# A change to a kernel

A Trainium2 kernel in raw Bass. Each change is traced through the code before it is run; then its result is given, and at the end why.

## The inputs

From the reference program:

~~~python
kernel_name = 'mk_metaformer_d2_conv_nhwc96_3df3f2'
~~~

The reference program's inputs, by name, type and shape:

~~~text
x: float32 [32, 56, 56, 96]
L0_conv_w_f: float32 [96, 195]
L0_conv_b_f: float32 [195]
L0_conv_w_ft: float32 [96, 99]
L0_conv_b_ft: float32 [99]
L0_conv_k_sp0: float32 [3, 3, 1, 96]
L0_conv_k_sp1: float32 [5, 5, 1, 96]
L0_conv_k_t0: float32 [3, 1, 96]
L0_conv_k_t1: float32 [5, 1, 96]
L0_conv_w_h: float32 [96, 96]
L0_conv_b_h: float32 [96]
L0_conv_w_ht: float32 [96, 96]
L0_conv_b_ht: float32 [96]
L0_conv_w_proj: float32 [96, 96]
L0_conv_b_proj: float32 [96]
L0_ffn_W1: float32 [384, 96]
L0_ffn_b1: float32 [384]
L0_ffn_W2: float32 [96, 384]
L0_ffn_b2: float32 [96]
L1_conv_kernel: float32 [5, 5, 96]
L1_conv_alpha: float32 [1, 1]
L1_conv_bias: float32 [1, 1]
L1_ffn_W1: float32 [384, 96]
L1_ffn_b1: float32 [384]
L1_ffn_W2: float32 [96, 384]
L1_ffn_b2: float32 [96]
~~~

## The kernel

This version passes the check below. Parts that the changes do not touch are left out, as marked.

~~~python
from contextlib import ExitStack
import concourse.bass as bass
from concourse import mybir
ALU = mybir.AluOpType
ACT = mybir.ActivationFunctionType
AX = mybir.AxisListType
F32 = mybir.dt.float32
F16 = mybir.dt.float16
FP8 = mybir.dt.float8e5
C = 96
T = 8
VIDEOS = 4
W = 56
ROW_PAIRS = W // 2
POS = 2 * W
TOK = T * POS
HALF = TOK // 2
TP = 128
TPOS = TP // T
TT = POS // TPOS
# ... lines 21 to 32 stand in the diff
    def straight(k):
        body(k, k % unroll, lambda s: 0 <= k + s < count)
    first = (count - lead) % unroll
    for k in range(-lead, first):
        straight(k)
    with eng.Fori(0, (count - lead) // unroll) as turn:
        for i in range(unroll):
            body(unroll * turn + (first + i), (first + i) % unroll, lambda s: True)
    for k in range(count - lead, count):
        straight(k)
def metaformer(nc, x, w_f, b_f, w_ft, b_ft, k_sp0, k_sp1, k_t0, k_t1, w_h, b_h, w_ht, b_ht,
# ... lines 44 to 50 stand in the diff
    out_rows = out.rearrange("(v t) (k r) w c -> v k (r w) t c", t=T, r=2)
    cursor = [nc.sbuf_base + (-nc.sbuf_base) % 64]
    def place(name, shape, dt):
        size = {F32: 4, F16: 2, FP8: 1}[dt]
        for d in shape[1:]:
            size *= d
        t = nc.alloc_sbuf_tensor_at(name, shape, dt, offset=cursor[0])
        cursor[0] += size + (-size) % 32
        return t
    spat = place("spat", [POS, T, ROW_PAIRS, CG], F32)
    second = place("second", [TP, T * ROW_PAIRS * C], F32)
    temp = second[:, 0:TT * ROW_PAIRS * CG].rearrange("p (k c) -> p k c", c=CG)
# ... lines 63 to 67 left out
    wproj = place("wproj", [C + 1, C], F32)
    ident = place("ident", [TP, TP], F32)
    tmean = place("tmean", [TP, TP], F32)
# ... lines 71 to 82 left out
    norm_base = cursor[0]
    xc = place("xc", [POS, 2, T, C], F32)
    xn = place("xn", [POS, 2, T, C], F32)
    phase_base = cursor[0]
    p_w1 = [place(f"p_w1{i}", [128, HB, C], F32) for i in range(2)]
    p_w2 = [place(f"p_w2{i}", [C, HID], F32) for i in range(2)]
    p_b1 = [place(f"p_b1{i}", [128, HB], F32) for i in range(2)]
# ... lines 90 to 97 stand in the diff
    spare = TT * ROW_PAIRS * CG
    a_q = second[0:C, spare:spare + 2 * TOK].rearrange("c (u n) -> c u n", u=2)
    end = [cursor[0]]
    cursor[0] = norm_base
    b_wt = place("b_wt", [TP, DEEP, 2, TP], F32)
    b_w0 = place("b_w0", [POS, DEEP, KC], F32)
    b_w1 = place("b_w1", [POS, DEEP, KC], F32)
    NT, NS = TT * ROW_PAIRS, T * ROW_PAIRS
    g1t = place("g1t", [TP, 2, NT], F32)
    g2t = place("g2t", [TP, 2, NT], F32)
    g3t = place("g3t", [TP, 2, NT], F32)
    p1t = place("p1t", [TP, 2, NT], F32)
    p2t = place("p2t", [TP, NT], F32)
    p3t = place("p3t", [TP, NT], F32)
    acct = place("acct", [TP, 2, NT], F32)
# ... lines 113 to 119 left out
    end.append(cursor[0])
    cursor[0] = norm_base
    c_s = place("c_s", [POS, T, CG], F32)
    c_t = place("c_t", [TP, TT, C], F32)
    c_q = second[0:C, spare:spare + 2 * TOK].rearrange("c (u n) -> c u n", u=2)
# ... lines 125 to 127 left out
    c_qm = place("c_qm", [C, HALF], F32)
    c_prod = place("c_prod", [C + 1, TOK], F32)
    c_wh = place("c_wh", [CG + 1, T, C], F32)
    end.append(cursor[0])
    cursor[0] = phase_base
    f_xT = place("f_xT", [C, TOK], FP8)
    f_h16 = place("f_h16", [128, 2, HB, HALF], F16)
    f_h8 = place("f_h8", [128, 2, HB, HALF], FP8)
# ... lines 136 to 138 left out
    d_xc, d_sq = f_out[:, 0], f_out[:, 1]
    end.append(cursor[0])
    assert max(end) <= nc.sbuf_usable_end, (end, nc.sbuf_usable_end)
    with ExitStack() as ctx:
# ... lines 143 to 148 stand in the diff
            def __init__(self, p, slot=0):
                self.slot = slot
                self.summed = sem(p + "_summed")
                self.centred = sem(p + "_centred")
# ... lines 153 to 157 left out
        nA, nD = Norm("a"), Norm("d", 2)
        nF = [Norm("f0"), Norm("f1")]
        a_x_in = [sem(f"a_x_in{u}") for u in range(2)]
        a_tr = sem("a_transposed")
        a_xT_ready = sem("a_xT_ready")
        a_q_mm, a_s_mm, a_t_mm = sem("a_q_mm"), sem("a_s_mm"), sem("a_t_mm")
        a_q_out, a_s_out, a_t_out = sem("a_q_out"), sem("a_s_out"), sem("a_t_out")
        a_q_stored = [sem(f"a_q_stored{u}") for u in range(2)]
        a_ones = sem("a_ones_row")
# ... lines 167 to 170 left out
        b_g1t, b_g1s, b_g2t, b_g2s, b_g3t = (sem(n) for n in ("b_g1t", "b_g1s", "b_g2t", "b_g2s", "b_g3t"))
        b_sum = sem("b_frame_sums")
        b_p1s, b_p2s, b_outs = (sem(n) for n in ("b_p1s", "b_p2s", "b_s_done"))
# ... lines 174 to 180 stand in the diff
        c_ms, c_mt, c_qm_done, c_prod_done, c_proj, c_out = (sem(n) for n in ("c_mod_s", "c_mod_t", "c_q_mod_s", "c_product", "c_projected", "c_out"))
        c_ones = sem("c_ones_rows")
        class Ffn:
            def __init__(self, p):
                self.added = sem(p + "_added")
# ... lines 186 to 195 left out
        sF = [Ffn("f0"), Ffn("f1")]
        f_stored = [sem(f"f_stored{u}") for u in range(2)]
        g_w_in = [sem(f"g_w_in{u}") for u in range(DEEP)]
        g_mm, g_gate, g_mul, g_out = sem("g_conv_mm"), sem("g_gate"), sem("g_gated"), sem("g_done")
        N_CONST = 3
        NORM, HIDDEN, RESULT = (4, 3), (2, 1), (1, 0)
        R = ROW_PAIRS
        def wait_all(eng, *pairs):
            values = [(sm, eng.to_reg(START + val)) for sm, val in pairs]
            eng.wait_ge(s_const, N_CONST)
            for sm, val in values:
                eng.wait_ge(sm, val)
        def after_F1(eng, v):
            wait_all(eng, (sF[1].out, 2 * R * v),
                     *((f_stored[u], 16 * (R // 2) * v) for u in range(2)))
        def after_A(eng, v):
            wait_all(eng, *((sm, 2 * R * v + 2 * R) for sm in (a_q_out, a_s_out, a_t_out)),
# ... lines 213 to 215 left out
        def after_C(eng, v):
            wait_all(eng, (c_out, 2 * R * v + 2 * R))
        def after_F0(eng, v):
            wait_all(eng, (sF[0].out, 2 * R * v + 2 * R), (nD.normed, R * v + R))
        def after_G(eng, v):
            wait_all(eng, (g_out, C * v + C))
        def norm_centre(dve, s, n, u, src, dst):
            nc.vector.tensor_reduce(st_sum[:, s.slot + u, :], src, AX.X, ALU.add).then_inc(s.summed, 1)
            dve.wait_ge(s.summed, START + n + 1)
            nc.vector.scalar_tensor_tensor(out=dst, in0=st_sum[:, s.slot + u, :].unsqueeze(2).to_broadcast([POS, T, C]),
                                           scalar=1.0 / C, in1=src, op0=ALU.mult, op1=ALU.subtract, reverse1=True).then_inc(s.centred, 1)
        def norm_square(act, s, n, src, dst):
            act.wait_ge(s.centred, START + n + 1)
            nc.scalar.activation(dst, src, ACT.Square).then_inc(s.squared, 1)
        def norm_var(dve, s, n, u, src):
            dve.wait_ge(s.squared, START + n + 1)
            nc.vector.tensor_reduce(st_var[:, s.slot + u, :], src, AX.X, ALU.add).then_inc(s.var, 1)
        def norm_scale(pool, s, n, u, eps, src, dst, dynamic):
            wait_all(pool, (s.var, n + 1))
            i = s.slot + u
            nc.gpsimd.tensor_scalar(st_eps[:, i, :], st_var[:, i, :], 1.0 / C, eps, ALU.mult, ALU.add).then_inc(s.eps, 1)
# ... lines 237 to 242 left out
            nc.gpsimd.tensor_tensor(dst, src, st_rstd[:, i, :].unsqueeze(2).to_broadcast([POS, T, C]),
                                    ALU.mult).then_inc(s.normed, 1)
        def start(eng, *sems):
            for sm in sems:
                eng.sem_inc(sm, START)
        block = ctx.enter_context(nc.Block())
        @block.sync
        def _(sp):
# ... lines 251 to 256 stand in the diff
                    sp.dma_start(t[C:C + 1, :], row(b)).then_inc(s_load, 16)
                sp.dma_start(ident[:], identity).then_inc(s_load, 16)
                sp.dma_start(tmean[:], frame_mean).then_inc(s_load, 16)
                for l in range(2):
                    w1, b1, w2, b2 = ffn[l]
                    sp.dma_start(p_w1[l][:], w1.rearrange("(m p) c -> p m c", p=128)).then_inc(s_load, 16)
                    sp.dma_start(p_w2[l][:], w2).then_inc(s_load, 16)
                    sp.dma_start(p_b1[l][:], b1.rearrange("(m p) -> p m", p=128)).then_inc(s_load, 16)
# ... lines 265 to 303 stand in the diff
                        if live(0):
                            sp.wait_ge(b_s1, START + n + 1)
                        sp.dma_start(b_w0[:, j, :], band_s[0][k + 4]).then_inc(b_w0_in[j], 16)
# ... lines 307 to 310 left out
                        sp.dma_start(b_w1[:, j, :], band_s[1][k + 4]).then_inc(b_w1_in[j], 16)
                steps(sp, C, 4, phase_b, 4)
                after_B(sp, v)
                wait_all(sp, (c_rows, 2 * v + 2))
                def phase_c(k, u, live):
                    n = R * v + k
                    if live(2):
                        if live(0):
                            sp.wait_ge(c_qm_done, START + 2 * n + 2)
                        sp.dma_start(c_q[:, u, :], q_dram[n + 2]).then_inc(c_q_in[u], 16)
                        if live(0):
                            sp.wait_ge(c_out, START + 2 * n + 2)
# ... lines 323 to 329 stand in the diff
                            sp.wait_ge(g_mm, START + C * v + k + 1)
                        sp.dma_start(b_w0[:, j, :], band_s[2][k + 4]).then_inc(g_w_in[j], 16)
                steps(sp, C, 4, phase_g, 4)
                after_G(sp, v)
                def phase_f(k, u, live):
                    if live(0):
                        sp.wait_ge(sF[1].out, START + 2 * (R * v + k) + 2)
                        sp.dma_start(out_rows[v, k], f_out[:, u]).then_inc(f_stored[u], 16)
                steps(sp, R, 0, phase_f)
# ... lines 339 to 341 left out
        def _(pe):
            start(pe, a_tr, a_q_mm, a_s_mm, a_t_mm, b_t1, b_s1, b_t2, b_s2, b_tm, c_means, c_rows, c_trs, c_trt, c_ms, c_mt, c_proj, g_mm,
                  *(sm for s in sF for sm in (s.tr, s.h_mm, s.y_mm)))
# ... lines 345 to 351 left out
            def ffn_phase(v, l):
                s, nf = sF[l], nF[l]
                def transposes(h, n, w):
# ... lines 355 to 357 left out
                    for j in range(4 * h, 4 * h + 4):
                        mm = nc.tensor.transpose(ps[0:C, 0, POS * (j % 4):POS * (j % 4) + POS], xn[:, w, j, :], ident[0:POS, 0:POS])
                    mm.then_inc(s.tr, 1)
                def body(k, u, live):
                    nh, nr = R * v + k + HIDDEN[l], R * v + k + RESULT[l]
                    for h in range(2):
                        if live(HIDDEN[l]):
                            wait_all(pe, (s.xT, 2 * nh + h + 1),
                                     *[(s.h16, 2 * nh + h - 1)] * live(RESULT[l]))
                            for m in range(HB):
                                mm = nc.tensor.matmul(ps[:, 2 + HB * h + m, 0:HALF], w1q[l][:, 128 * m:128 * m + 128],
                                                      f_xT[:, HALF * h:HALF * h + HALF], start=True, stop=True)
                            mm.then_inc(s.h_mm, 1)
# ... lines 371 to 373 left out
                        if live(RESULT[l]):
                            wait_all(pe, (s.h8[h], nr + 1),
                                     (s.y16, 2 * nr + h))
                            for j in range(4):
                                for m in range(HB):
                                    mm = nc.tensor.matmul(ps[0:POS, 1, C * j:C * j + C], f_h8[:, h, m, POS * j:POS * j + POS],
                                                          w2q[l][:, m, :], start=(m == 0), stop=(m == HB - 1))
                            mm.then_inc(s.y_mm, 1)
                steps(pe, R, HIDDEN[l] + 1, body)
            with pe.Fori(0, VIDEOS) as v:
                after_F1(pe, v)
                pe.wait_ge(a_ones, START + 2 * v + 2)
                def phase_a(k, u, live):
                    n = R * v + k
                    if live(0):
                        pe.wait_ge(a_xT_ready, START + 2 * n + 2)
                        pe.wait_ge(a_q_out, START + 2 * n)
                        for h in range(2):
                            nc.tensor.matmul(ps[0:C, 2 + h, 0:HALF], wf[:, 0:C], a_xT[:, u, HALF * h:HALF * h + HALF],
                                             start=True, stop=True).then_inc(a_q_mm, 1)
                        pe.wait_ge(a_s_out, START + 2 * n)
                        for j in range(T):
                            mm = nc.tensor.matmul(ps[0:POS, 4 + j // 4, CG * (j % 4):CG * (j % 4) + CG], a_xT[:, u, POS * j:POS * j + POS],
                                                  wf[:, C:2 * C + 3], start=True, stop=True)
                            if j % 4 == 3:
                                mm.then_inc(a_s_mm, 1)
                    if live(1):
                        pe.wait_ge(nA.normed, START + n + 2)
                        if live(0):
                            pe.wait_ge(a_xT_ready, START + 2 * n + 2)
                        for j in range(T):
                            mm = nc.tensor.transpose(ps[0:C, j // 4, POS * (j % 4):POS * (j % 4) + POS], xn[:, 1 - u, j, :], ident[0:POS, 0:POS])
                            if j % 4 == 3:
                                mm.then_inc(a_tr, 1)
                    if live(0):
                        pe.wait_ge(a_t_out, START + 2 * n)
                        for b in range(TT):
                            mm = nc.tensor.matmul(ps[:, 6 + b // 4, CG * (b % 4):CG * (b % 4) + CG], a_xT[:, u, b:b + TT * (TP - 1) + 1:TT],
                                                  wft[:, :], start=True, stop=True)
                            if b in (3, TT - 1):
                                mm.then_inc(a_t_mm, 1)
                steps(pe, R, 2, phase_a)
                after_A(pe, v)
                def band(bank, w, rhs):
# ... lines 418 to 424 stand in the diff
                    n = C * v + k
                    if live(3):
                        b, at = (j + 3) % DEEP, bass.ds(k + 3, 1)
                        pe.wait_ge(b_wt_in[b], START + 4 * C * v + 4 * (k + 3 - b) + 16)
                        pe.wait_ge(b_g1t, START + n + 3)
                        nc.tensor.matmul(ps[:, 0, 0:NT], b_wt[:, b, 0, :], temp[:, :, at].rearrange("p k o -> p (k o)"),
                                         start=True, stop=True).then_inc(b_t1, 1)
                        pe.wait_ge(b_w0_in[b], START + 4 * C * v + 4 * (k + 3 - b) + 16)
                        pe.wait_ge(b_g1s, START + n + 3)
                        band(1, b_w0[:, b], lambda lo, hi: spat[:, :, lo:hi, at].rearrange("p t k o -> p t (k o)")).then_inc(b_s1, 1)
                    if live(2):
                        b, u = (j + 2) % DEEP, j % 2
                        pe.wait_ge(b_g1t, START + n + 3)
                        pe.wait_ge(b_g2t, START + n + 2)
                        nc.tensor.matmul(ps[:, 2, 0:NT], b_wt[:, b, 1, :], g1t[:, u, :], start=True, stop=True).then_inc(b_t2, 1)
                        pe.wait_ge(b_w1_in[b], START + 4 * C * v + 4 * (k + 2 - b) + 16)
                        pe.wait_ge(b_g1s, START + n + 3)
                        pe.wait_ge(b_g2s, START + n + 2)
                        band(3, b_w1[:, b], lambda lo, hi: g1s[:, u, :, lo:hi]).then_inc(b_s2, 1)
                    if live(1):
                        pe.wait_ge(b_g2t, START + n + 2)
                        pe.wait_ge(b_g3t, START + n + 1)
                        nc.tensor.matmul(ps[:, 4, 0:NT], tmean[:], g2t[:, (j + 1) % 2, :], start=True, stop=True).then_inc(b_tm, 1)
                steps(pe, C, 3, phase_b, 4)
                after_B(pe, v)
                for t in range(T):
                    mm = nc.tensor.matmul(ps[0:C, 0, t:t + 1], sums[:, :, t], ones[:, 0:1], start=True, stop=True)
                mm.then_inc(c_means, 1)
                wait_all(pe, (c_g3, v + 1))
                for t in range(T):
                    mm = nc.tensor.matmul(ps[0:CG + 1, 6 + t // 4, C * (t % 4):C * (t % 4) + C], g3_cols[:, t, :], wh[0:C, :], start=True, stop=True)
                    if t % 4 == 3:
                        mm.then_inc(c_rows, 1)
# ... lines 458 to 473 stand in the diff
                                mm = nc.tensor.matmul(ps[0:C, 4, POS * (t % 4):POS * (t % 4) + POS], c_wh[:, t, :], c_sT[:, POS * t:POS * t + POS],
                                                      start=True, stop=True)
                            mm.then_inc(c_ms, 1)
# ... lines 477 to 489 stand in the diff
                            if b in (3, TT - 1):
                                mm.then_inc(c_trt, 1)
                steps(pe, R, 2, phase_c)
# ... lines 493 to 495 left out
                def phase_g(k, j, live):
                    n = C * v + k
                    if live(2):
                        b, at = (j + 2) % DEEP, bass.ds(k + 2, 1)
                        pe.wait_ge(g_w_in[b], START + 4 * C * v + 4 * (k + 2 - b) + 16)
                        if live(0):
                            pe.wait_ge(g_gate, START + n + 1)
                        band(j % 2, b_w0[:, b], lambda lo, hi: xn1[:, :, lo:hi, at].rearrange("p t k o -> p t (k o)")).then_inc(g_mm, 1)
                steps(pe, C, 2, phase_g, 4)
                after_G(pe, v)
# ... lines 506 to 512 stand in the diff
                nc.scalar.activation(w1q[l][:], ps[0:C, 2 * l, 0:HID], ACT.Copy, saturate=False).then_inc(s_quant, 1)
                nc.scalar.activation(w2q[l][:], ps[:, 2 * l + 1, 0:HB * C].rearrange("p (m c) -> p m c", m=HB), ACT.Copy, saturate=False).then_inc(s_quant, 1)
            act.wait_ge(s_strip, 32)
            for i in range(2):
# ... lines 517 to 529 stand in the diff
                def to_xT(h, n, read):
                    wait_all(act, (s.tr, 2 * n + h + 1), *[(s.h_mm, 2 * n + h - 1)] * read)
                    nc.scalar.activation(f_xT[:, HALF * h:HALF * h + HALF], ps[0:C, 0, 0:HALF], ACT.Copy, saturate=False).then_inc(s.xT, 1)
                def body(k, u, live):
                    n0, nn, nh, nr = (R * v + k + i for i in (0, norm, hid, res))
                    for h in range(2):
                        if live(res) and (l, h) != (1, 1):
                            wait_all(act, (s.relu, 2 * nr + h + 1),
                                     *[(s.y_mm, 2 * nr + h - 1)] * live(res - 1))
                            nc.scalar.activation(f_h8[:, h], f_h16[:, h], ACT.Copy, saturate=False).then_inc(s.h8[h], 1)
# ... lines 540 to 543 left out
                        if live(hid):
# ... lines 545 to 547 left out
                            nc.scalar.activation(f_h16[:, h], ps[:, 2 + HB * h:2 + HB * h + HB, 0:HALF], ACT.Copy).then_inc(s.h16, 1)
# ... lines 549 to 559 left out
                        if live(res):
                            act.wait_ge(s.y_mm, START + 2 * nr + h + 1)
                            act.wait_ge(s.yb, START + 2 * nr)
                            nc.scalar.activation(f_y[:, h], ps[0:POS, 1, 0:4 * C].rearrange("p (t c) -> p t c", t=4), ACT.Copy).then_inc(s.y16, 1)
                steps(act, R, norm, body)
            with act.Fori(0, VIDEOS) as v:
                after_F1(act, v)
                def phase_a(k, u, live):
# ... lines 568 to 572 left out
                    if live(0):
                        for h in range(2):
# ... lines 575 to 577 left out
                            nc.scalar.activation(a_q[:, u, HALF * h:HALF * h + HALF], ps[0:C, 2 + h, 0:HALF], ACT.Copy).then_inc(a_q_out, 1)
                    if live(1):
                        for h in range(2):
# ... lines 581 to 583 left out
                            nc.scalar.activation(a_xT[0:C, 1 - u, HALF * h:HALF * h + HALF], ps[0:C, h, 0:HALF], ACT.Copy).then_inc(a_xT_ready, 1)
                steps(act, R, 2, phase_a)
                after_A(act, v)
                def phase_b(k, j, live):
# ... lines 588 to 590 left out
                    if live(3):
                        act.wait_ge(b_t1, START + n + 4)
                        if live(1):
                            act.wait_ge(b_p1t, START + n + 2)
                            act.wait_ge(b_t2, START + n + 2)
                        nc.scalar.activation(g1t[:, w, :], ps[:, 0, 0:NT], ACT.Gelu).then_inc(b_g1t, 1)
# ... lines 597 to 600 left out
                        nc.scalar.activation(g1s[:, w], frames(1), ACT.Gelu).then_inc(b_g1s, 1)
                    if live(2):
                        act.wait_ge(b_t2, START + n + 3)
                        if live(0):
                            act.wait_ge(b_p2t, START + n + 1)
                            act.wait_ge(b_tm, START + n + 1)
                        nc.scalar.activation(g2t[:, u, :], ps[:, 2, 0:NT], ACT.Gelu).then_inc(b_g2t, 1)
# ... lines 608 to 611 left out
                        nc.scalar.activation(g2s[:, u], frames(3), ACT.Gelu).then_inc(b_g2s, 1)
                    if live(1):
# ... lines 614 to 616 left out
                        nc.scalar.activation(g3t[:, w, :], ps[:, 4, 0:NT], ACT.Gelu).then_inc(b_g3t, 1)
                steps(act, C, 3, phase_b, 4)
                after_B(act, v)
                wait_all(act, (c_means, v + 1), (b_cols, v + 1))
                nc.scalar.activation(g3_cols[:, :, CG - 1], ps[0:C, 0, 0:T], ACT.Gelu, scale=1.0 / (W * W)).then_inc(c_g3, 1)
                wait_all(act, (c_ones, 3 * v + 3))
                def phase_c(k, u, live):
                    n = R * v + k
                    if live(2):
                        act.wait_ge(c_ms, START + 2 * n + 4)
                        act.wait_ge(c_mt, START + 2 * n + 4)
                        for h in range(2):
                            act.wait_ge(c_trs, START + 2 * n + 4 + h + 1)
                            nc.scalar.activation(c_sT[0:CG, HALF * h:HALF * h + HALF], ps[0:CG, h, 0:HALF], ACT.Copy).then_inc(c_sT_ready, 1)
                        tT = c_tT[0:C, :].rearrange("p (i b) -> p b i", b=TT)
# ... lines 632 to 638 stand in the diff
                def phase_g(k, j, live):
                    n = C * v + k
                    u = j % 2
                    if live(2):
# ... lines 643 to 645 left out
                        nc.scalar.activation(conv_gate[:, u], ps[0:POS, u, 0:NS].rearrange("p (t k) -> p t k", t=T), ACT.Identity,
                                             scale=alpha[:], bias=gate_bias[:]).then_inc(g_gate, 1)
                steps(act, C, 2, phase_g, 4)
                after_G(act, v)
                ffn_phase(v, 1)
        @block.vector
        def _(dve):
# ... lines 653 to 658 stand in the diff
                nc.vector.tensor_copy(p_b28[l][:], p_b2[l][:], saturate=False).then_inc(s_b8, 1)
            dve.wait_ge(s_b8, 4)
            for l in range(2):
                nc.vector.tensor_copy(b1q[l][:], p_b18[l][:]).then_inc(s_b8, 1)
                nc.vector.tensor_copy(b2q[l][:], p_b28[l][:]).then_inc(s_b8, 1)
            dve.wait_ge(s_b8, 8)
            def ffn_phase(v, l):
                s, nf = sF[l], nF[l]
                norm, hid, res = NORM[l], HIDDEN[l], RESULT[l]
                chunk = lambda i: spat[:, :, bass.ds(i, 1), 0:C].rearrange("p t o c -> p (t o) c")
                def body(k, u, live):
                    n0, nn, nh, nr = (R * v + k + i for i in (0, norm, hid, res))
                    w = (u + norm) % 2
                    if live(norm):
                        wait_all(dve, *[(s.added, nn + 1)] * l,
# ... lines 674 to 678 left out
                    for h in range(2):
# ... lines 680 to 690 left out
                        if live(res):
                            dve.wait_ge(s.y16, START + 2 * nr + h + 1)
                            dve.wait_ge(s.out, START + 2 * nr)
                            nc.vector.tensor_tensor(f_yb[:, h], f_y[:, h], b2q[l][:].unsqueeze(1).to_broadcast([POS, 4, C]), ALU.add).then_inc(s.yb, 1)
# ... lines 695 to 704 left out
            with dve.Fori(0, VIDEOS) as v:
                after_F1(dve, v)
                dve.wait_ge(s_strip, 32)
                def phase_a(k, u, live):
                    n = R * v + k
                    if live(2):
                        dve.wait_ge(a_x_in[u], START + 8 * R * v + 8 * (k + 2 - u) + 16)
                        if live(0):
                            dve.wait_ge(nA.normed, START + n + 1)
# ... lines 714 to 721 left out
                    if live(0):
                        for h, (lo, hi) in enumerate(((0, 4), (4, TT))):
                            dve.wait_ge(a_t_mm, START + 2 * n + h + 1)
                            nc.vector.tensor_copy(temp[:, bass.ds(TT * k + lo, hi - lo), :],
                                                  ps[:, 6 + h, 0:CG * (hi - lo)].rearrange("p (b c) -> p b c", c=CG)).then_inc(a_t_out, 1)
                steps(dve, R, 2, phase_a)
                after_A(dve, v)
                gate = [spat[:, :, :, C + i] for i in range(2)]
                gate2t = temp[:, :, C + 2]
                def phase_b(k, j, live):
                    n = C * v + k
                    u, w = j % 2, (j + 1) % 2
                    if live(1):
                        wait_all(dve, (b_g2s, n + 2))
                        nc.vector.tensor_reduce(sums[:, bass.ds(k + 1, 1), :].rearrange("p o t -> p (o t)"), g2s[:, w], AX.X, ALU.add).then_inc(b_sum, 1)
                        dve.wait_ge(b_outs, START + n + 1)
                        nc.vector.tensor_tensor(p2s[:], g2s[:, w], gate[1], ALU.mult).then_inc(b_p2s, 1)
                    if live(2):
                        dve.wait_ge(b_g1s, START + n + 3)
                        if live(0):
                            dve.wait_ge(b_outs, START + n + 1)
                        nc.vector.tensor_tensor(p1s[:, u], g1s[:, u], gate[0], ALU.mult).then_inc(b_p1s, 1)
                    if live(0):
                        dve.wait_ge(b_g3t, START + n + 1)
                        dve.wait_ge(b_outt, START + n)
                        nc.vector.tensor_tensor(p3t[:], g3t[:, u, :], gate2t, ALU.mult).then_inc(b_p3t, 1)
                    if live(1):
                        dve.wait_ge(b_p2s, START + n + 2)
                        dve.wait_ge(b_p1s, START + n + 2)
                        nc.vector.tensor_tensor(spat[:, :, :, bass.ds(k + 1, 1)].rearrange("p t k o -> p t (k o)"), p1s[:, w], p2s[:], ALU.add).then_inc(b_outs, 1)
                    if live(0):
                        dve.wait_ge(b_acct, START + n + 1)
                        dve.wait_ge(b_p3t, START + n + 1)
                        nc.vector.tensor_tensor(temp[:, :, bass.ds(k, 1)].rearrange("p k o -> p (k o)"), acct[:, u, :], p3t[:], ALU.add).then_inc(b_outt, 1)
                steps(dve, C, 3, phase_b, 4)
                after_B(dve, v)
                for h in range(2):
                    wait_all(dve, (c_rows, 2 * v + h + 1))
                    nc.vector.tensor_tensor(c_wh[:, 4 * h:4 * h + 4, :], ps[0:CG + 1, 6 + h, 0:4 * C].rearrange("p (t c) -> p t c", t=4),
# ... lines 761 to 781 stand in the diff
                after_C(dve, v)
                ffn_phase(v, 0)
                after_F0(dve, v)
                def phase_g(k, j, live):
                    n = C * v + k
                    u = j % 2
                    if live(1):
                        w = 1 - u
                        dve.wait_ge(g_gate, START + n + 2)
                        if live(0):
                            dve.wait_ge(g_out, START + n)
                        nc.vector.tensor_tensor(gated[:, w], conv_gate[:, w], xn1[:, :, :, bass.ds(k + 1, 1)].rearrange("p t k o -> p t (k o)"), ALU.mult).then_inc(g_mul, 1)
                    if live(0):
                        x_k = xn1[:, :, :, bass.ds(k, 1)].rearrange("p t k o -> p t (k o)")
                        dve.wait_ge(g_mul, START + n + 1)
                        nc.vector.tensor_tensor(x_k, gated[:, u], x_k, ALU.add).then_inc(g_out, 1)
                steps(dve, C, 2, phase_g, 4)
                after_G(dve, v)
# ... lines 800 to 811 stand in the diff
            pool.wait_ge(s_b8, 8)
            pool.wait_ge(s_quant, 4)
            pool.sem_inc(s_const, 1)
            def ffn_phase(v, l):
                norm = NORM[l]
                def body(k, u, live):
                    if l == 1 and live(norm + 1):
                        at = bass.ds(k + norm + 1, 1)
                        x_k = spat[:, :, at, 0:C].rearrange("p t o c -> p (t o) c")
                        nc.gpsimd.tensor_tensor(x_k, x_k, xn1[:, :, at, :].rearrange("p t o c -> p (t o) c"), ALU.add).then_inc(sF[1].added, 1)
# ... lines 822 to 824 left out
                    if l == 0 and live(0):
                        norm_scale(pool, nD, R * v + k, u, EPS_C, d_xc, xn1[:, :, bass.ds(k, 1), :].rearrange("p t o c -> p (t o) c"), True)
                steps(pool, R, norm + l, body)
            with pool.Fori(0, VIDEOS) as v:
                after_F1(pool, v)
                pool.wait_ge(s_const, N_CONST)
                for u in range(2):
                    nc.gpsimd.memset(a_xT[C:C + 1, u, :], 1.0).then_inc(a_ones, 1)
                wait_all(pool, (a_ones, 2 * v + 2))
                def phase_a(k, u, live):
                    if live(2):
                        norm_scale(pool, nA, R * v + k + 2, u, EPS_C, xc[:, u], xn[:, u], False)
                steps(pool, R, 2, phase_a)
                after_A(pool, v)
                gate = [temp[:, :, C + i] for i in range(2)]
                nc.gpsimd.memset(g3_cols, 0.0).then_inc(b_cols, 1)
                wait_all(pool, (b_cols, v + 1))
                def phase_b(k, j, live):
                    n = C * v + k
                    u, w = j % 2, (j + 1) % 2
                    if live(1):
                        pool.wait_ge(b_g2t, START + n + 2)
                        pool.wait_ge(b_acct, START + n + 1)
                        nc.gpsimd.tensor_tensor(p2t[:], g2t[:, w, :], gate[1], ALU.mult).then_inc(b_p2t, 1)
                    if live(2):
                        pool.wait_ge(b_g1t, START + n + 3)
                        if live(0):
                            pool.wait_ge(b_acct, START + n + 1)
                        nc.gpsimd.tensor_tensor(p1t[:, u, :], g1t[:, u, :], gate[0], ALU.mult).then_inc(b_p1t, 1)
                    if live(1):
                        pool.wait_ge(b_p2t, START + n + 2)
                        pool.wait_ge(b_p1t, START + n + 2)
                        if live(0):
                            pool.wait_ge(b_outt, START + n)
                        nc.gpsimd.tensor_tensor(acct[:, w, :], p1t[:, w, :], p2t[:], ALU.add).then_inc(b_acct, 1)
                steps(pool, C, 3, phase_b, 4)
                after_B(pool, v)
                nc.gpsimd.memset(c_sT[C:CG + 1, :], 1.0).then_inc(c_ones, 1)
                for t in (c_tT, c_prod):
# ... lines 864 to 877 stand in the diff
                after_G(pool, v)
                ffn_phase(v, 1)
_INS = ["x", "L0_conv_w_f", "L0_conv_b_f", "L0_conv_w_ft", "L0_conv_b_ft", "L0_conv_k_sp0", "L0_conv_k_sp1", "L0_conv_k_t0",
# ... lines 881 to 883 left out
def kernel(**inputs):
# ... lines 885 to 890 left out
    def given(name, array):
        array = _np.ascontiguousarray(array)
        arrays[f"in_{name}_dram"] = array
        a[name] = nc.dram_tensor(f"in_{name}_dram", array.shape, _mybir.dt.from_np(array.dtype), kind="ExternalInput").ap()
    for name in _INS:
        given(name, inputs[name])
    given("identity", _np.eye(TP, dtype=_np.float32))
    given("frame_mean", _np.kron(_np.full((T, T), 1.0 / T, _np.float32), _np.eye(TPOS, dtype=_np.float32)))
    out = nc.dram_tensor("out_0_dram", (VIDEOS * T, W, W, C), F32, kind="ExternalOutput").ap()
# ... lines 900 to 903 left out
~~~

## The check

Each version is built for the chip and then run in the instruction-level simulator with its race detector on. The run must end, and the outputs must be finite and agree with the reference within bounds. A version can fail by a data race, a semaphore race, a deadlock, NaN or inf, wrong values, a read of memory that it has not written, or a refusal by the build. The simulator fills memory that was never written with NaN and refuses most reads of bytes that still belong to an earlier tile. The race detector takes semaphore waits and drains, with what follows from them, as order. Queue order serves between TensorE's matmuls and transposes, except in the row-tile case below; on another engine it does not order a compute instruction's write after an earlier compute instruction's read, whatever the distance. It also counts as data races, when nothing orders them, two engines on one PSUM bank and 32-partition quadrant, reads included; two matmuls from different row tiles of one tiling mode into one bank and quadrant; and two Pool instructions in which different Q7 cores both read or both write the same 16 partitions, the cores being counted from each operand's start partition. A wait on an engine's compute instruction covers its earlier compute instructions. Most reads of SBUF or PSUM bytes last written under another tensor's name are refused, padding included.

## Change 1, to the kernel above

~~~diff
--- before.py
+++ after.py
@@ -21,12 +21,13 @@
 CG = C + 3
 HID = 4 * C
 HB = HID // 128
-SHIFTS = 2 * W - 1
-BANDS = 7
-STRIP = BANDS * SHIFTS
 TSTRIP = 2 * TP - 1
 DEEP = 4
 KC = 3 * POS
+STRIP = KC + POS - 1
+EDGES = {0: 0, 1: 1, W - 2: 3, W - 1: 4}
+INNER = 2
+STRIPS = 5
 EPS_C, EPS_T = 1e-6, 1e-5
 START = 1
 def steps(eng, count, lead, body, unroll=2):
@@ -44,7 +45,7 @@
                w_proj, b_proj, ffn, l1_kernel, l1_alpha, l1_bias, identity, frame_mean, out):
     q_dram = nc.dram_tensor("q_scratch", (VIDEOS * ROW_PAIRS, C, TOK), F32).ap()
     strip_t = nc.dram_tensor("strip_t", (C, 2, TSTRIP), F32).ap()
-    strip_s = nc.dram_tensor("strip_s", (C, 3, STRIP), F32).ap()
+    strip_s = nc.dram_tensor("strip_s", (C, 3, STRIPS, STRIP), F32).ap()
     band_t = nc.dram_tensor("band_t", (C, TP, 2, TP), F32).ap()
     band_s = [nc.dram_tensor(f"band_s{i}", (C, POS, KC), F32).ap() for i in range(3)]
     x_rows = x.rearrange("(v t) (k r) w c -> v k (r w) t c", t=T, r=2)
@@ -90,8 +91,11 @@
     p_b2 = [place(f"p_b2{i}", [POS, C], F32) for i in range(2)]
     p_b18 = [place(f"p_b18{i}", [128, HB], FP8) for i in range(2)]
     p_b28 = [place(f"p_b28{i}", [POS, C], FP8) for i in range(2)]
-    p_strips = nc.alloc_sbuf_tensor_at("p_strips", [C, 2 * TSTRIP + 3 * STRIP], F32,
-                                       offset=nc.sbuf_base + (-nc.sbuf_base) % 64)
+    p_taps_t = [place(f"p_taps_t{i}", [C, k.shape[0]], F32) for i, k in enumerate((k_t0, k_t1))]
+    p_taps_s = [place(f"p_taps_s{i}", [C, k.shape[0], k.shape[1]], F32) for i, k in enumerate((k_sp0, k_sp1, l1_kernel))]
+    cursor[0] = nc.sbuf_base + (-nc.sbuf_base) % 64
+    p_strip_t = place("p_strip_t", [C, 2, TSTRIP], F32)
+    p_strip_s = place("p_strip_s", [C, 3, STRIPS, STRIP], F32)
     cursor[0] = phase_base
     a_x = place("a_x", [POS, 2, T, C], F32)
     a_xT = place("a_xT", [C + 1, 2, TOK], F32)
@@ -143,6 +147,7 @@
         def sem(name):
             return ctx.enter_context(nc.semaphore(name))
         ps = ctx.enter_context(nc.psum_tensor("ps", [128, 8, 512], F32))
+        s_taps_in = sem("taps_loaded")
         s_load, s_zero, s_tap, s_strip, s_band, s_band1 = (sem(n) for n in ("w_loaded", "strips_zeroed", "taps_placed", "strips_stored", "bands_built", "bands1_built"))
         s_const, s_wT, s_quant, s_b8 = (sem(n) for n in ("constants_set", "w_transposed", "w_quantised", "b_quantised"))
         class Norm:
@@ -174,7 +179,7 @@
         b_p1t, b_p2t, b_acct, b_p3t, b_outt = (sem(n) for n in ("b_p1t", "b_p2t", "b_acct", "b_p3t", "b_t_done"))
         b_cols = sem("b_g3_cols_zero")
         c_means, c_g3, c_rows, c_wh_ready = sem("c_means"), sem("c_g3"), sem("c_mean_rows"), sem("c_wh_ready")
-        c_in = sem("c_staged")
+        c_s_in, c_t_in = sem("c_s_staged"), sem("c_t_staged")
         c_q_in = [sem(f"c_q_in{u}") for u in range(2)]
         c_x_in = [sem(f"c_x_in{u}") for u in range(2)]
         c_trs, c_trt, c_sT_ready, c_tT_ready = sem("c_trs"), sem("c_trt"), sem("c_sT_ready"), sem("c_tT_ready")
@@ -251,6 +256,11 @@
             start(sp, *a_x_in, *a_q_stored, *b_wt_in, *b_w0_in, *b_w1_in, *c_q_in, *c_x_in, *g_w_in, *f_stored)
             row = lambda b: b.rearrange("(o n) -> o n", o=1)
             with nc.allow_non_contiguous_dma(reason="taps and biases across partitions, once"):
+                for t, k in zip(p_taps_t, (k_t0, k_t1)):
+                    sp.dma_start(t[:], k.rearrange("a o c -> c (a o)")).then_inc(s_taps_in, 16)
+                for t, k in zip(p_taps_s, (k_sp0.rearrange("a b o c -> a b (o c)"), k_sp1.rearrange("a b o c -> a b (o c)"), l1_kernel)):
+                    for a in range(k.shape[0]):
+                        sp.dma_start(t[:, a, :], k[a].rearrange("b c -> c b")).then_inc(s_taps_in, 16)
                 sp.dma_start(wh[0:C, :], w_h).then_inc(s_load, 16)
                 for t, w, b in ((wf, w_f, b_f), (wft, w_ft, b_ft), (wht, w_ht, b_ht), (wproj, w_proj, b_proj)):
                     sp.dma_start(t[0:C, :], w).then_inc(s_load, 16)
@@ -265,39 +275,27 @@
                     sp.dma_start(p_b2[l][:], row(b2).to_broadcast([POS, C])).then_inc(s_load, 16)
                 sp.dma_start(alpha[:], l1_alpha.to_broadcast([POS, 1])).then_inc(s_load, 16)
                 sp.dma_start(gate_bias[:], l1_bias.to_broadcast([POS, 1])).then_inc(s_load, 16)
-                sp.wait_ge(s_zero, 2)
+                sp.wait_ge(s_zero, 1)
                 sp.dma_start(wh[CG:CG + 1, :], row(b_h)).then_inc(s_load, 16)
-                for i, k in enumerate((k_t0, k_t1)):
-                    n_k = k.shape[0]
-                    for j in range(n_k):
-                        at = i * TSTRIP + TP - 1 + TPOS * (n_k // 2 - j)
-                        sp.dma_start(p_strips[:, at:at + 1], k[j].rearrange("o c -> c o")).then_inc(s_tap, 16)
-                for i, k in enumerate((k_sp0, k_sp1, l1_kernel)):
-                    n_k = k.shape[0]
-                    half = n_k // 2
-                    s0 = 2 * TSTRIP + i * STRIP
-                    for j in range(n_k):
-                        kj = k[:, j].rearrange("a o c -> c (a o)") if len(k.shape) == 4 else k[:, j].rearrange("a c -> c a")
-                        at = s0 + (BANDS // 2 - half) * SHIFTS + W - 1 + half - j
-                        sp.dma_start(p_strips[:, at:at + (n_k - 1) * SHIFTS + 1:SHIFTS], kj).then_inc(s_tap, 16)
-            sp.wait_ge(s_tap, 16 * 21)
-            sp.dma_start(strip_t, p_strips[:, 0:2 * TSTRIP].rearrange("c (i n) -> c i n", i=2)).then_inc(s_strip, 16)
-            sp.dma_start(strip_s, p_strips[:, 2 * TSTRIP:].rearrange("c (i n) -> c i n", i=3)).then_inc(s_strip, 16)
+            sp.wait_ge(s_tap, 67)
+            sp.dma_start(strip_t, p_strip_t[:]).then_inc(s_strip, 16)
+            sp.dma_start(strip_s, p_strip_s[:]).then_inc(s_strip, 16)
             sp.wait_ge(s_strip, 32)
             sp.wait_ge(s_const, N_CONST)
             with sp.Fori(0, VIDEOS) as v:
                 after_F1(sp, v)
                 def phase_a(k, u, live):
-                    if live(2):
-                        if live(0):
-                            sp.wait_ge(nA.centred, START + R * v + k + 1)
-                        sp.dma_start(a_x[:, u], x_rows[v, k + 2]).then_inc(a_x_in[u], 16)
+                    if live(3):
+                        w = 1 - u
+                        if live(1):
+                            sp.wait_ge(nA.centred, START + R * v + k + 2)
+                        sp.dma_start(a_x[:, w], x_rows[v, k + 3]).then_inc(a_x_in[w], 16)
                     if live(0):
                         sp.wait_ge(a_q_out, START + 2 * (R * v + k) + 2)
                         sp.dma_start(q_dram[R * v + k], a_q[:, u, :]).then_inc(a_q_stored[u], 16)
-                steps(sp, R, 2, phase_a)
+                steps(sp, R, 3, phase_a)
                 after_A(sp, v)
-                sp.wait_ge(s_band, 16 * 26)
+                sp.wait_ge(s_band, 16 * 22)
                 def phase_b(k, j, live):
                     n = C * v + k
                     if live(4):
@@ -323,7 +321,7 @@
                         sp.dma_start(c_x[:, u], x_rows[v, k + 2]).then_inc(c_x_in[u], 16)
                 steps(sp, R, 2, phase_c)
                 after_F0(sp, v)
-                sp.wait_ge(s_band1, 16 * 12)
+                sp.wait_ge(s_band1, 16 * 10)
                 def phase_g(k, j, live):
                     if live(4):
                         if live(0):
@@ -418,7 +416,7 @@
                     o = ps[0:POS, bank, 0:NS].rearrange("p (t k) -> p t k", t=T)
                     for i, off in enumerate((0, -1, 1)):
                         lo, hi = max(0, -off), R - max(0, off)
-                        mm = nc.tensor.matmul(o[:, :, lo:hi], w[:, POS * (1 + off):POS * (2 + off)], rhs(lo + off, hi + off),
+                        mm = nc.tensor.matmul(o[:, :, lo:hi], w[:, POS * (1 - off):POS * (2 - off)], rhs(lo + off, hi + off),
                                               start=(i == 0), stop=(i == 2))
                     return mm
                 def phase_b(k, j, live):
@@ -458,16 +456,8 @@
                 wait_all(pe, (c_ones, 3 * v + 3), (c_wh_ready, 2 * v + 2))
                 def phase_c(k, u, live):
                     n = R * v + k
-                    if live(0):
-                        pe.wait_ge(c_prod_done, START + 2 * n + 2)
-                        pe.wait_ge(c_out, START + 2 * n)
-                        for j in range(T):
-                            mm = nc.tensor.matmul(ps[0:POS, 6 + j // 4, C * (j % 4):C * (j % 4) + C], c_prod[:, POS * j:POS * j + POS],
-                                                  wproj[:], start=True, stop=True)
-                            if j % 4 == 3:
-                                mm.then_inc(c_proj, 1)
-                    if live(1):
-                        for h in range(2):
+                    for h in range(2):
+                        if live(1):
                             pe.wait_ge(c_sT_ready, START + 2 * n + 4)
                             pe.wait_ge(c_qm_done, START + 2 * n + 2 + h)
                             for t in range(4 * h, 4 * h + 4):
@@ -477,13 +467,22 @@
                             pe.wait_ge(c_tT_ready, START + 2 * n + 4)
                             pe.wait_ge(c_prod_done, START + 2 * n + 2 + h)
                             nc.tensor.matmul(ps[0:C, 5, 0:HALF], wht[:], c_tT[:, HALF * h:HALF * h + HALF], start=True, stop=True).then_inc(c_mt, 1)
-                    if live(2):
-                        pe.wait_ge(c_in, START + 2 * n + 6)
+                        if h == 0 and live(0):
+                            pe.wait_ge(c_prod_done, START + 2 * n + 2)
+                            pe.wait_ge(c_out, START + 2 * n)
+                            for j in range(T):
+                                mm = nc.tensor.matmul(ps[0:POS, 6 + j // 4, C * (j % 4):C * (j % 4) + C], c_prod[:, POS * j:POS * j + POS],
+                                                      wproj[:], start=True, stop=True)
+                                if j % 4 == 3:
+                                    mm.then_inc(c_proj, 1)
+                    if live(2):
+                        pe.wait_ge(c_s_in, START + n + 3)
                         pe.wait_ge(c_sT_ready, START + 2 * n + 4)
                         for j in range(T):
                             mm = nc.tensor.transpose(ps[0:CG, j // 4, POS * (j % 4):POS * (j % 4) + POS], c_s[:, j, :], ident[0:POS, 0:POS])
                             if j % 4 == 3:
                                 mm.then_inc(c_trs, 1)
+                        pe.wait_ge(c_t_in, START + n + 3)
                         pe.wait_ge(c_tT_ready, START + 2 * n + 4)
                         for b in range(TT):
                             mm = nc.tensor.transpose(ps[0:C, 2 + b // 4, TP * (b % 4):TP * (b % 4) + TP], c_t[:, b, :], ident[:])
@@ -506,7 +505,7 @@
                 ffn_phase(v, 1)
         @block.scalar
         def _(act):
-            start(act, a_q_out, a_xT_ready, b_g1t, b_g1s, b_g2t, b_g2s, b_g3t, c_g3, c_sT_ready, c_tT_ready, g_gate,
+            start(act, a_q_out, a_xT_ready, b_g1t, b_g1s, b_g2t, b_g2s, b_g3t, c_g3, c_t_in, c_sT_ready, c_tT_ready, g_gate,
                   nA.squared, nD.squared, nF[0].squared, nF[1].squared, *(sm for s in sF for sm in (s.xT, s.h16, s.y16, s.h8[0])), sF[0].h8[1])
             act.wait_ge(s_wT, 12)
             for l in range(2):
@@ -517,13 +516,13 @@
                 src = bass.AP(tensor=strip_t.tensor, offset=i * TSTRIP + TP - 1, ap=[[2 * TSTRIP, C], [-1, TP], [1, TP]])
                 act.dma_start(band_t[:, :, i, :], src).then_inc(s_band, 16)
             for i in range(3):
-                for off in (-1, 0, 1):
+                done = (s_band, s_band, s_band1)[i]
+                columns = [(w, 1, EDGES[w]) for w in EDGES] + [(2, W - 4, INNER)]
+                for w, count, strip in columns:
                     for r in range(2):
-                        for r2 in range(2):
-                            first = i * STRIP + SHIFTS * (BANDS // 2 + 2 * off + r - r2) + W - 1
-                            src = bass.AP(tensor=strip_s.tensor, offset=first, ap=[[3 * STRIP, C], [-1, W], [1, W]])
-                            col = POS * (1 + off) + W * r2
-                            act.dma_start(band_s[i][:, W * r:W * r + W, col:col + W], src).then_inc((s_band, s_band, s_band1)[i], 16)
+                        src = bass.AP(tensor=strip_s.tensor, offset=(STRIPS * i + strip) * STRIP + POS - 1 - W * r - w,
+                                      ap=[[3 * STRIPS * STRIP, C], [-1, count], [1, KC]])
+                        act.dma_start(band_s[i][:, W * r + w:W * r + w + count, :], src).then_inc(done, 16)
             def ffn_phase(v, l):
                 s, nf = sF[l], nF[l]
                 norm, hid, res = NORM[l], HIDDEN[l], RESULT[l]
@@ -632,7 +631,10 @@
                         for h, (lo, hi) in enumerate(((0, 4), (4, TT))):
                             act.wait_ge(c_trt, START + 2 * n + 4 + h + 1)
                             nc.scalar.activation(tT[:, lo:hi, :], ps[0:C, 2 + h, 0:TP * (hi - lo)].rearrange("p (b i) -> p b i", i=TP), ACT.Copy).then_inc(c_tT_ready, 1)
-                steps(act, R, 2, phase_c)
+                    if live(3):
+                        wait_all(act, (c_trt, 2 * n + 6))
+                        nc.scalar.activation(c_t[:], temp[:, bass.ds(TT * (k + 3), TT), 0:C], ACT.Copy).then_inc(c_t_in, 1)
+                steps(act, R, 3, phase_c)
                 after_C(act, v)
                 ffn_phase(v, 0)
                 after_F0(act, v)
@@ -653,6 +655,21 @@
             start(dve, a_s_out, a_t_out, b_sum, b_p1s, b_p2s, b_outs, b_p3t, b_outt, c_wh_ready, c_qm_done, c_prod_done, c_out, g_mul, g_out,
                   *(sm for s in (nA, nD, *nF) for sm in (s.summed, s.centred, s.var)),
                   *(sm for s in sF for sm in (s.relu, s.yb, s.out)), sF[1].h8[1])
+            dve.wait_ge(s_taps_in, 16 * 15)
+            dve.wait_ge(s_zero, 3)
+            for i, taps in enumerate(p_taps_t):
+                n_k = taps.shape[1]
+                for b in range(n_k):
+                    at = TP - 1 - TPOS * (b - n_k // 2)
+                    nc.vector.tensor_copy(p_strip_t[:, i, at:at + 1], taps[:, b:b + 1]).then_inc(s_tap, 1)
+            for i, taps in enumerate(p_taps_s):
+                n_k = taps.shape[1]
+                for a in range(n_k):
+                    for b in range(n_k):
+                        d = b - n_k // 2
+                        lo, hi = max(0, d), STRIPS - max(0, -d)
+                        at = 2 * POS - 1 - W * (a - n_k // 2) - d
+                        nc.vector.tensor_copy(p_strip_s[:, i, lo:hi, at:at + 1], taps[:, a, b:b + 1].unsqueeze(1).to_broadcast([C, hi - lo, 1])).then_inc(s_tap, 1)
             dve.wait_ge(s_load, 16 * 22)
             for l in range(2):
                 nc.vector.tensor_copy(p_b18[l][:], p_b1[l][:], saturate=False).then_inc(s_b8, 1)
@@ -761,21 +778,21 @@
                                             wh[:].unsqueeze(1).to_broadcast([CG + 1, 4, C]), ALU.add).then_inc(c_wh_ready, 1)
                 def phase_c(k, u, live):
                     n = R * v + k
-                    if live(0):
-                        for h in range(2):
+                    for h in range(2):
+                        cols = slice(HALF * h, HALF * h + HALF)
+                        if live(1):
+                            dve.wait_ge(c_ms, START + 2 * n + 2 + h + 1)
+                            dve.wait_ge(c_q_in[1 - u], START + 8 * R * v + 8 * (k + u) + 16)
+                            dve.wait_ge(c_prod_done, START + 2 * n + 2 + h)
+                            nc.vector.tensor_tensor(c_qm[:], ps[0:C, 4, 0:HALF], c_q[:, 1 - u, cols], ALU.mult).then_inc(c_qm_done, 1)
+                        if live(0):
                             dve.wait_ge(c_proj, START + 2 * n + h + 1)
                             dve.wait_ge(c_x_in[u], START + 8 * R * v + 8 * (k - u) + 16)
                             nc.vector.tensor_tensor(spat[:, 4 * h:4 * h + 4, bass.ds(k, 1), 0:C].rearrange("p t o c -> p (t o) c"),
                                                     ps[0:POS, 6 + h, 0:4 * C].rearrange("p (t c) -> p t c", t=4), c_x[:, u, 4 * h:4 * h + 4], ALU.add).then_inc(c_out, 1)
-                    if live(1):
-                        for h in range(2):
-                            cols = slice(HALF * h, HALF * h + HALF)
-                            dve.wait_ge(c_ms, START + 2 * n + 2 + h + 1)
-                            dve.wait_ge(c_q_in[1 - u], START + 8 * R * v + 8 * (k + u) + 16)
-                            dve.wait_ge(c_prod_done, START + 2 * n + 2 + h)
-                            nc.vector.tensor_tensor(c_qm[:], ps[0:C, 4, 0:HALF], c_q[:, 1 - u, cols], ALU.mult).then_inc(c_qm_done, 1)
+                        if live(1):
                             dve.wait_ge(c_mt, START + 2 * n + 2 + h + 1)
-                            dve.wait_ge(c_proj, START + 2 * n + 2)
+                            dve.wait_ge(c_proj, START + 2 * n + h + 1)
                             dve.wait_ge(c_qm_done, START + 2 * n + 2 + h + 1)
                             nc.vector.tensor_tensor(c_prod[0:C, cols], ps[0:C, 5, 0:HALF], c_qm[:], ALU.mult).then_inc(c_prod_done, 1)
                 steps(dve, R, 2, phase_c)
@@ -800,12 +817,12 @@
                 ffn_phase(v, 1)
         @block.gpsimd
         def _(pool):
-            start(pool, a_ones, c_ones, b_cols, b_p1t, b_p2t, b_acct, c_in, sF[1].added,
+            start(pool, a_ones, c_ones, b_cols, b_p1t, b_p2t, b_acct, c_s_in, sF[1].added,
                   *(sm for s in (nA, nD, *nF) for sm in (s.eps, s.rstd, s.normed)))
             nc.gpsimd.memset(wh[C:CG + 1, :], 0.0).then_inc(s_zero, 1)
             pool.wait_ge(s_zero, 1)
-            nc.gpsimd.memset(p_strips[:], 0.0).then_inc(s_zero, 1)
-            pool.wait_ge(s_zero, 2)
+            nc.gpsimd.memset(p_strip_t[:], 0.0).then_inc(s_zero, 1)
+            nc.gpsimd.memset(p_strip_s[:], 0.0).then_inc(s_zero, 1)
             nc.gpsimd.memset(ones[:], 1.0).then_inc(s_const, 1)
             nc.gpsimd.memset(minus_half[:], -0.5).then_inc(s_const, 1)
             pool.wait_ge(s_const, 2)
@@ -864,14 +881,11 @@
                     nc.gpsimd.memset(t[C:C + 1, :], 1.0).then_inc(c_ones, 1)
                 wait_all(pool, (c_ones, 3 * v + 3))
                 def phase_c(k, u, live):
-                    n = R * v + k
-                    if live(2):
-                        at = bass.ds(k + 2, 1)
-                        wait_all(pool, (c_trs, 2 * n + 4))
-                        nc.gpsimd.tensor_copy(c_s[:], spat[:, :, at, :].rearrange("p t o c -> p (t o) c")).then_inc(c_in, 1)
-                        wait_all(pool, (c_trt, 2 * n + 4))
-                        nc.gpsimd.tensor_copy(c_t[:], temp[:, bass.ds(TT * (k + 2), TT), 0:C]).then_inc(c_in, 1)
-                steps(pool, R, 2, phase_c)
+                    if live(3):
+                        at = bass.ds(k + 3, 1)
+                        wait_all(pool, (c_trs, 2 * (R * v + k) + 6))
+                        nc.gpsimd.tensor_copy(c_s[:], spat[:, :, at, :].rearrange("p t o c -> p (t o) c")).then_inc(c_s_in, 1)
+                steps(pool, R, 3, phase_c)
                 after_C(pool, v)
                 ffn_phase(v, 0)
                 after_F0(pool, v)
~~~

### Trace

1. The hunks in order.
- Constants: STRIP = 336 + 112 - 1 = 447, five strips per spatial kernel.
- DRAM `strip_s` becomes (C, 3, 5, 447).
- SBUF: `p_taps_t`, `p_taps_s` follow `p_b28`; `p_strip_t`, `p_strip_s` go at the SBUF base.
- Semaphores: `s_taps_in` is new; `c_in` splits into `c_s_in`, `c_t_in`.
- sp prologue: 15 tap loads; `s_zero` wait 1; `s_tap` wait 67.
- sp phase_a: lead 3, slot `w = 1 - u`. Band waits 22 and 10.
- PE: `band` column block uses `1 - off`; phase_c interleaves projection (banks 6, 7) with modulation (banks 4, 5).
- act: 10 band DMAs per kernel; `c_t` staging, lead 3.
- dve: tap placement; phase_c interleaved. pool: two strip memsets; `c_s` staging, lead 3.

2. Tap counts. Do 15, 67 and 22 agree with the kernels? The old 21 was temporal taps plus spatial sizes. Now 2 + S = 15 gives S = 13, so the temporal taps are 8. Then 67 - 8 = 59 = 9 + 25 + 25, and 3 + 5 + 5 = 13. Sizes up to 5 also suit bands spanning only the neighbouring row pairs. `s_band` gets 2 temporal increments plus 2 × 10, which is 22; `s_band1` gets 10. The counts agree.

3. Strip algebra. The row for input position q = 56r + w starts at 111 - q, so band[q, col] = strip[111 - q + col]. A tap sits at `2 * POS - 1 - W * (a - n_k // 2) - d`, so col = 112 + q - 56·da - d. The output position relative to this pair is p = q - 56·da - d, meaning input = p + 56·da + d, a correlation. Input pair k + off feeding output pair k needs block 1 - off, which is what `w[:, POS * (1 - off):POS * (2 - off)]` takes. Tap indices span 223 ± 114, that is 109 to 337 of 447; reads span 0 to 446. In bounds.

4. Do taps wrap across image columns? Output column w - d must lie in 0..55. For d = 2, lo = 2, so strips 0 and 1 (w = 0, 1) are excluded. For d = 1 strip 0 is excluded. For d = -1, hi = 4 excludes strip 4 (w = 55); d = -2 excludes strips 3 and 4 (w = 54, 55). INNER covers w = 2..53, count 52 = `W - 4`. Every row of both r halves is written once, and zeros come from the memset. Temporal: `TP - 1 - TPOS * (b - n_k // 2)` equals the removed `TP - 1 + TPOS * (n_k // 2 - j)`. Closed.

5. Prologue order. `dve.wait_ge(s_taps_in, 16 * 15)` is the full total of 15 DMAs, which the Trainium skill's DMA page says is what shows all data landed. `dve.wait_ge(s_zero, 3)` covers the `wh` memset and both strip memsets. sp's wait of 1 can be met only by the `wh` memset, since pool waits for it before issuing the others. The two strip memsets touch different bytes and both start at partition 0, so each core writes its own partitions. The 67 copies write distinct columns, and sp stores after 67. No cycle: pool's memsets wait only on `s_zero` 1. The copies' operands are fp32 SBUF; the broadcast [C, hi - lo, 1] matches the destination.

6. Aliasing. `p_strip_t` (2040, padded to 2048) plus `p_strip_s` (26820, padded) end near 28.9 KB, inside `spat` (8·28·99·4 = 88704). The dve writer of `spat` first meets `dve.wait_ge(s_strip, 32)`. `p_taps` starts 6464 bytes above `phase_base` and ends before about 6850: inside `a_xT` (from 6144), partitions 0..95. Pool's early ones memset touches partition 96 only. act's write to `a_xT[0:C, ...]` follows `a_tr`, which follows `nA.normed`, then `s.var` from dve, behind the tap reads in dve order. `a_xT` is fully rewritten before it is read. Closed.

7. Phase A, sp. k = -3 loads row 0 in slot 0; k = -2 row 1 in slot 1; k = -1 row 2 in slot 0 after centred START + 28v + 1, chunk 0. At k = 10, row 13 goes to slot 1 after chunk 11 is centred. `first` = 25 % 2 = 1, the loop runs k = 1..24, and k = 24 loads row 27; 25..27 only store. The dve wait `8 * (k + 2 - u) + 16` gives 16 per earlier row of the slot, which still matches.
Can the earlier wait deadlock, as it precedes the store of row k? centred(k+1) is in dve step k - 1, behind `a_t_mm` of row k - 2, behind `a_q_out` of earlier rows, whose slots depend on stores sp issued in earlier steps. The act slot wait is left out, but a two-slot buffer needs only store n - 2. No cycle.

8. Phase C staging. Pool at k stages row k + 3 after `c_trs` reaches START + 2(k+3), all transposes of row k + 2. PE for row k + 2 waits `c_s_in` START + n + 3, exactly k + 3 copies. At k = -3, v = 0 the wait is START, supplied by PE's `start`. act writes `c_t` row k + 3 after `c_trt` 2n + 6, the transposes of row k + 2; PE waits `c_t_in` START + n + 3. Both new semaphores are in their engine's `start`. Does act block itself? act step k needs `c_ms` through row k + 1 and `c_trs`, `c_trt` of row k + 2; PE step k produces them using `c_t` row k + 2 from act step k - 1. act reads `temp` after `after_B`; dve writes `spat` row k while pool reads row k + 3. Last load: k = 24, row 27.

9. Phase C interleave. PE at middle k = 10: ms h0 and mt h0 of row 11, projection of row 10, then ms h1 after `c_qm_done` 2n + 3, mt h1 after `c_prod_done` 2n + 3. dve: qm h0(11), out h0(10), prod h0(11), then h1. Of PE's work in this step, qm h0 needs only ms h0; out h0 needs the projection, issued before PE's h1 waits; prod h0 releases mt h1. No cycle.
sp: `c_q` row 12 waits `c_qm_done` of row 10, `c_x` row 12 waits `c_out` of row 10; dve step 10 uses `c_q` row 11 and `c_x` row 10, both issued earlier.

10. Is the weakened `c_proj` wait safe? `c_prod` half h is rewritten after START + 2n + h + 1. Projection j = 0..3 reads columns 0..447, and HALF = 448, so the first increment covers exactly half 0; half 1 waits for both. Bank 6 is read after the first increment while bank 7 is written: different banks, which the skill's PSUM page allows. Refilling 6 and 7 waits `c_out` START + 2n. Bank 4 is rewritten after `c_qm_done`, bank 5 after `c_prod_done`. `c_qm` h1 is written after `c_prod_done` 2n + 3. At k = -1, v = 0 the wait value is 0, trivially true; at k = 27 only projection and out remain.

11. Weighing: no fault found. The riskiest new access is the dve write of `c_prod` half h during the projection, closed by `dve.wait_ge(c_proj, START + 2 * n + h + 1)` with HALF = 4·POS. Residual doubt is in left-out lines and in source-side rearrangements. The forecast is a pass.

Verdict before the run: it passes the check (chance of passing: 88 in 100).

### Result

The version passed the check.

## Why change 1 passed

A near version failed with a data race:

~~~text
RaceCondition: Serialization hazard (Pool instruction with Q7 core 0 writing SBUF partitions 96-111 then Pool instruction with Q7 core 6 writing SBUF partitions 96-111): the earlier instruction is Pool instruction #5 and engine Pool is only synchronized with Pool instructions through #4 when the current instruction issues; two Q7 cores both reading, or both writing, the same 16 SBUF partitions at the same time can corrupt data and hang the Pool engine (seen on trn2 hardware). Make the Pool engine wait for the earlier instruction's completion before it issues the current one.
Earlier instruction:
[cut]
~~~

From that version to this one:

~~~diff
--- before.py
+++ after.py
@@ -276,5 +276,5 @@
                 sp.dma_start(alpha[:], l1_alpha.to_broadcast([POS, 1])).then_inc(s_load, 16)
                 sp.dma_start(gate_bias[:], l1_bias.to_broadcast([POS, 1])).then_inc(s_load, 16)
-                sp.wait_ge(s_zero, 2)
+                sp.wait_ge(s_zero, 1)
                 sp.dma_start(wh[CG:CG + 1, :], row(b_h)).then_inc(s_load, 16)
             sp.wait_ge(s_tap, 67)
@@ -821,4 +821,5 @@
                   *(sm for s in (nA, nD, *nF) for sm in (s.eps, s.rstd, s.normed)))
             nc.gpsimd.memset(wh[C:CG + 1, :], 0.0).then_inc(s_zero, 1)
+            pool.wait_ge(s_zero, 1)
             nc.gpsimd.memset(p_strip_t[:], 0.0).then_inc(s_zero, 1)
             nc.gpsimd.memset(p_strip_s[:], 0.0).then_inc(s_zero, 1)
~~~

The fragile place is Pool's prologue. `nc.gpsimd.memset(wh[C:CG + 1, :], 0.0)` starts at partition 96, and the check counts Q7 cores from each operand's start, so its core 0 writes the group 96-111. A later memset from partition 0 that reaches past partition 95 writes that group with core 6. The strip memsets do not: they end at partition 95. The likely later writer is `nc.gpsimd.memset(ones[:], 1.0)`: its placement is left out, but it multiplies `sums`, which is reduced from 112-partition frames.

The near version lacked `pool.wait_ge(s_zero, 1)` after the `wh` memset, and no other Pool wait stood before `ones`. Its message names exactly core 0 then core 6 on 96-111, with Pool synchronized only through the instruction before the earlier one; the pair is likely `wh` then `ones`. The passing version has that wait, so the `wh` memset is complete first. The kernel before the change had it too, and the later wait for 2, which this change drops, is not needed: from start 0 each core keeps its own partitions.

With the wait, `sp.wait_ge(s_zero, 1)` can be met only by the `wh` memset. The rule comes from the message and the stated check; the GPSIMD page agrees that consecutive Pool instructions are no barrier between cores.

The trace in hindsight. The forecast was right. Step 5 came nearest: it noted that pool waits for the `wh` memset before issuing the others and that the strip memsets share a start. It used that wait only for the semaphore count and never tested `wh` against `ones` on partitions 96-111, so the real risk was closed only in part. Step 10 is false in "At k = -1, v = 0 the wait value is 0": that holds for h = 0; for h = 1 it is 1, met by PE's `start`. Step 7 rested on a left-out act wait, and step 6 on left-out `spat` writes. The pass settles those doubts for the simulator; the chip was not run.

To carry over. When Pool memsets in a prologue are split or their waits moved, count the Q7 cores of each from its own start partition, and check that a completion wait separates an operand starting at partition 96 from any later one starting at 0 that reaches past partition 95.
